# A change to a kernel

A Trainium2 kernel in Tile. Each change is traced through the code before it is run; then its result is given, and at the end why.

## The inputs

From the reference program:

~~~python
kernel_name = 'mk_conv_preact_d4_conv_nchw128_c5f77c'
~~~

The reference program's inputs, by name, type and shape:

~~~text
x: float32 [8, 128, 56, 56]
L0_conv_W_qkv: float32 [128, 384]
L0_conv_b_qkv: float32 [384]
L0_conv_lepe_w: float32 [128, 1, 3, 3]
L0_conv_lepe_b: float32 [128]
L0_conv_W_o: float32 [128, 128]
L0_conv_b_o: float32 [128]
L1_conv_gamma: float32 [128]
L1_conv_beta: float32 [128]
L1_conv_w_in: float32 [256, 128]
L1_conv_b_in: float32 [256]
L1_conv_w_ih: float32 [512, 256]
L1_conv_b_ih: float32 [512]
L1_conv_w_hh: float32 [512, 512]
L1_conv_b_hh: float32 [512]
L1_conv_w_out: float32 [128, 512]
L1_conv_b_out: float32 [128]
L2_conv_w3: float32 [128, 128, 3, 3]
L2_conv_w1: float32 [128, 128]
L2_conv_b: float32 [128, 128]
L3_conv_w1: float32 [128, 128, 3, 3]
L3_conv_w2: float32 [128, 128, 3, 3]
L3_conv_gamma1: float32 [128]
L3_conv_beta1: float32 [128]
L3_conv_mean1: float32 [128]
L3_conv_var1: float32 [128]
L3_conv_gamma2: float32 [128]
L3_conv_beta2: float32 [128]
L3_conv_mean2: float32 [128]
L3_conv_var2: float32 [128]
~~~

## The kernel

This version passes the check below. Parts that the changes do not touch are left out, as marked.

~~~python
import itertools
from contextlib import ExitStack
import ml_dtypes
import numpy as np
import concourse.bass as bass
import concourse.tile as tile
from concourse import mybir
from concourse._compat import with_exitstack
F32 = mybir.dt.float32
I32 = mybir.dt.int32
BF16 = mybir.dt.bfloat16
U32 = mybir.dt.uint32
# ... lines 13 to 15 left out
PSUM = bass.MemoryType.PSUM
P = 128
B = 8
HW = 56
NPX = HW * HW
NW = 7
WS = 8
NWIN = NW * NW
WPX = WS * WS
BLK = NW * WPX
NBLK = NPX // BLK
TOPK = 4
QSCALE = 128.0 ** -0.5
RIN, RH = 256, 512
KI, KH = RIN // P, RH // P
PW = HW + 2
EPS = 1e-5
NCH = 17
TC = 186
LEAD = NCH * TC - NPX
WARM = 56
CL = P // 4
# ... lines 38 to 40 left out
def conv_stack_kernel(ctx: ExitStack, tc: tile.TileContext, a: dict, out: bass.AP):
    nc = tc.nc
    const = ctx.enter_context(tc.tile_pool(name="const", bufs=1))
    xpool = ctx.enter_context(tc.tile_pool(name="x", bufs=1))
    small = ctx.enter_context(tc.tile_pool(name="small", bufs=2))
    dram = ctx.enter_context(tc.tile_pool(name="dram", bufs=1, space=bass.MemoryType.DRAM))
    X = xpool.tile([P, B, NPX], F32, name="X")
    xkeep = dram.tile([B, P, NPX], F32, name="xkeep")
    def load_const(name, shape, pool=None):
        t = (pool or const).tile(shape, F32, name=f"c_{name}", tag=f"c_{name}")
        nc.scalar.dma_start(t, a[name])
        return t
    def load_x(b, lo, hi, engine):
        cols = slice(lo * BLK, hi * BLK)
        engine.dma_start(X[:, b, cols], a["x"][b][:, cols])
    for lo, hi in ((0, 2), (2, 4), (4, 6), (6, 7)):
# ... lines 57 to 63 stand in the diff
    nc.vector.memset(eps, EPS)
    def inv_std(var, n, name):
        sd = small.tile([P, n], F32, name=f"sd_{name}", tag=f"sd{n}")
        nc.scalar.activation(sd, var, AF.Sqrt, bias=eps)
        r = small.tile([P, n], F32, name=f"r_{name}", tag=f"r{n}")
        nc.vector.reciprocal(r, sd)
        return sd, r
    def channel_stats(b, mv, name):
        st = small.tile([P, NBLK, 6], F32, name=f"st_{name}", tag="st")
        for i in range(NBLK):
            nc.vector.bn_stats(st[:, i, :], X[:, b, i * BLK : (i + 1) * BLK])
        nc.vector.bn_aggr(mv, st.rearrange("p i s -> p (i s)"))
    def group_stats(mean, var, n, psum, tag, name):
        pm = psum.tile([P, n], F32, name=f"pm_{name}", tag=tag)
        nc.tensor.matmul(pm, gavg, mean, start=True, stop=True)
        gm = small.tile([P, n], F32, name=f"gm_{name}", tag=f"gm{n}")
        nc.vector.tensor_copy(gm, pm)
        d = small.tile([P, n], F32, name=f"d_{name}", tag=f"d{n}")
        nc.vector.tensor_sub(d, mean, gm)
        e = small.tile([P, n], F32, name=f"e_{name}", tag=f"e{n}")
        nc.vector.tensor_mul(e, d, d)
        nc.vector.tensor_add(e, e, var)
        pv = psum.tile([P, n], F32, name=f"pv_{name}", tag=tag)
        nc.tensor.matmul(pv, gavg, e, start=True, stop=True)
        return gm, d, pv
    def group_norm(b, psum, tag, name, mv=None):
        if mv is None:
            mv = small.tile([P, 2], F32, name=f"mv_{name}", tag="mv")
            channel_stats(b, mv, name)
        gm, _, pv = group_stats(mv[:, 0:1], mv[:, 1:2], 1, psum, tag, name)
        _, r = inv_std(pv, 1, name)
        return gm, r
    keep = ctx.enter_context(tc.tile_pool(name="keep", bufs=1))
    broken = keep.tile([1, 1], I32, name="broken")
    bg = keep.tile([P, KH], F32, name="bg")
    held = keep.tile([P, KH * (NCH - 1) * B // 16], F32, name="held")
    between = ExitStack()
    samp = between.enter_context(tc.tile_pool(name="samp", bufs=2))
    with ExitStack() as l0:
        c0 = l0.enter_context(tc.tile_pool(name="c0", bufs=1))
        strip = l0.enter_context(tc.tile_pool(name="strip", bufs=2))
        win = l0.enter_context(tc.tile_pool(name="win", bufs=2))
        ps_s = l0.enter_context(tc.tile_pool(name="ps_s", bufs=1, space=PSUM))
        ps_t = l0.enter_context(tc.tile_pool(name="ps_t", bufs=1, space=PSUM))
        def load(name, shape, src, engine, dtype=F32):
# ... lines 109 to 115 left out
        for lo, hi in ((0, 4), (4, 7)):
# ... lines 117 to 127 left out
        RING = 6
        ring = c0.tile([P, 4 * RING + 1, P], F32, name="ring", tag="ring")
# ... lines 130 to 145 left out
        qs, ks, selrs, v3s, lepes, os_, st1, norms = {}, {}, {}, {}, {}, {}, {}, {}
# ... lines 147 to 151 left out
        def psum(shape, name, dtype=F32):
            pool, tag = begun[-1] if begun else next(banks)
            return pool.tile(shape, dtype, name=name, tag=tag)
        def store(wait, engine, dst, src):
# ... lines 156 to 159 left out
        def measure(b):
            st = norms[b] = {}
            mv = small.tile([P, 2], F32, name=f"mv0_{b}", tag="mv0", bufs=3)
            stt = small.tile([P, NBLK, 6], F32, name=f"st0_{b}", tag="st0", bufs=3)
            def stats(i):
                nc.vector.bn_stats(stt[:, i, :], X[:, b, i * BLK : (i + 1) * BLK])
                if i == NBLK - 1:
                    nc.vector.bn_aggr(mv, stt.rearrange("p i s -> p (i s)"))
            def mean_mm():
                st["pm"] = psum([P, 1], f"pm0_{b}")
                nc.tensor.matmul(st["pm"], gavg, mv[:, 0:1], start=True, stop=True)
            def mean_end():
                st["gm"] = small.tile([P, 1], F32, name=f"gm0_{b}", tag="gm0", bufs=4)
                nc.vector.tensor_copy(st["gm"], st["pm"])
                d = small.tile([P, 1], F32, name=f"d0_{b}", tag="d0")
                nc.vector.tensor_sub(d, mv[:, 0:1], st["gm"])
                st["e"] = small.tile([P, 1], F32, name=f"e0_{b}", tag="e0")
                nc.vector.tensor_mul(st["e"], d, d)
                nc.vector.tensor_add(st["e"], st["e"], mv[:, 1:2])
            def var_mm():
                st["pv"] = psum([P, 1], f"pv0_{b}")
                nc.tensor.matmul(st["pv"], gavg, st["e"], start=True, stop=True)
            def first_root():
                sd = small.tile([P, 1], F32, name="sd0", tag="sd1")
# ... lines 184 to 191 left out
                nc.vector.tensor_scalar(v, st["pv"], EPS, None, ALU.add)
# ... lines 193 to 201 left out
        def preparation(b):
            st = norms.pop(b)
            xm = samp.tile([P, NWIN], F32, name=f"xm_{b}", tag="xm", bufs=1)
            first = samp.tile([P, NWIN, WPX], F32, name="vp_first", tag="kT") if b == 0 else None
            kT = samp.tile([P, NWIN, WPX], F32, name=f"kT_{b}", tag="kT")
            ks[b] = kT
            def normalise(i, scalar=False):
                dst = xw[:, i * NW : (i + 1) * NW, :].rearrange("p j (u v) -> p j u v", v=WS)
                src = X[:, b, i * BLK : (i + 1) * BLK].rearrange("p (u j v) -> p j u v", u=WS, v=WS)
# ... lines 211 to 213 left out
                    nc.vector.tensor_scalar(dst, src, st["gm"], st["r"], ALU.subtract, ALU.mult)
# ... lines 215 to 217 left out
            def normal(i):
                normalise(i)
                sums(i)
# ... lines 221 to 351 left out
                nc.vector.scalar_tensor_tensor(X[:, b, cols], st["py"], bo, X[:, b, cols], ALU.add, ALU.add)
# ... lines 353 to 361 left out
        ET = mybir.EngineType
        known = {}
        landed = [tc.alloc_semaphore(f"landed{k}") for k in range(RING)]
# ... lines 365 to 395 left out
        def fetch(p, last=None):
            for W, t in itertools.product((2 * p, 2 * p + 1), range(TOPK)):
# ... lines 398 to 408 left out
                dma.then_inc(landed[W % RING], 16)
                tc.no_tile_sem_insts.add(dma.ins.name)
# ... lines 411 to 463 left out
        def values(p):
            s_ = pairs[p]
            flat = ring.rearrange("p s c -> p (s c)")
            for W in (2 * p, 2 * p + 1):
                nc.tensor.wait_ge(landed[W % RING], 16 * (TOPK - W % 2) * (W // RING + 1))
            po = s_["po"] = psum([P, 2, 2, WPX], f"po_{p}")
            for o in range(2):
                for h in range(2):
                    for c in range(2):
                        for g in range(4):
# ... lines 474 to 478 left out
                            tc.declare_no_dep(mm.ins, group=f"rows{2 * p + o}", reason="waits on landed")
# ... lines 480 to 482 left out
            t = s_["turned"] = win.tile([P, 2, 4, CL], F32, name=f"turned_{p}", tag="turned", bufs=1)
# ... lines 484 to 516 left out
        def job(ready, due, get, scalar=False, size=ONE, name=None, behind=()):
# ... lines 518 to 523 left out
        order.enter_context(tc.manual_schedule(engines={ET.PE, ET.Activation, ET.DVE, ET.Pool}))
        def warm(n, cols):
            t = psum([P, cols], "warm")
            zeros = vrow[0].rearrange("p u v -> p (u v)")
            for _ in range(n):
                nc.tensor.matmul(t, zeros[:, :P], zeros[:, :cols], start=True, stop=True)
# ... lines 530 to 532 left out
        stats, mean, var = made[measure, 0] = measure(0)
# ... lines 534 to 540 left out
        _, keys, image, pixels, means, route, normalise, sums = made[preparation, 0] = preparation(0)
# ... lines 542 to 630 left out
        for lo, hi, n, f in sorted(loose, key=lambda t: t[0]):
# ... lines 632 to 652 left out
        at = 2 + KI
# ... lines 654 to 670 left out
        def rest():
# ... lines 672 to 715 left out
    def warm(n, psum, tag):
        t = psum.tile([P, P], F32, name="warm", tag=tag)
        for _ in range(n):
            nc.tensor.matmul(t, gavg, gavg, start=True, stop=True)
    with ExitStack() as l1:
        c1 = l1.enter_context(tc.tile_pool(name="c1", bufs=1))
        pre = ExitStack()
        ps_1 = pre.enter_context(tc.tile_pool(name="ps_1", bufs=1, space=PSUM))
        whh, wih, win_t, wout = weights
        at = np.cumsum([0] + [n for _, n in VECTORS])
        gamma, beta, bin_, bih, bhh, bout = (vecs[:, lo:hi] for lo, hi in zip(at, at[1:]))
        borders = pre.enter_context(ExitStack())
        borders.enter_context(tc.manual_schedule(engines={mybir.EngineType.PE}))
# ... lines 729 to 735 left out
        gm, d, pv = group_stats(mean, var, B, ps_1, "pa", "l1")
        warm(14, ps_1, "pa")
        sd, r = inv_std(pv, B, "l1")
# ... lines 739 to 753 left out
        nc.vector.tensor_scalar(vb, vb, 1.0 / B, None, ALU.mult)
        sdb, rb = inv_std(vb, 1, "l1b")
        nc.scalar.activation(root, sdb, AF.Tanh)
        nc.vector.tensor_mul(rb, rb, gamma)
        scl = keep.tile([P, B], F32, name="scl")
        nc.vector.tensor_scalar(scl, r, rb, None, ALU.mult)
        pre.close()
        fast = ExitStack()
        row = fast.enter_context(tc.tile_pool(name="row", bufs=2))
        ps_r = fast.enter_context(tc.tile_pool(name="ps_r", bufs=1, space=PSUM))
        ps_a = fast.enter_context(tc.tile_pool(name="ps_a", bufs=1, space=PSUM))
        NC = NCH * B
        blocks = wih.rearrange("p k (f i c) -> p k i f c", i=2, c=P)
        mixed = c1.tile([P, 4, KH // 2, P], F32, name="mixed")
        nc.gpsimd.tensor_tensor(mixed[:, 0], blocks[:, 0, 1], blocks[:, 1, 1], ALU.add)
        nc.gpsimd.tensor_tensor(mixed[:, 1], mixed[:, 0], blocks[:, 0, 0], ALU.subtract)
        nc.gpsimd.tensor_tensor(mixed[:, 2], blocks[:, 0, 0], blocks[:, 0, 1], ALU.subtract)
        nc.gpsimd.tensor_tensor(mixed[:, 3], blocks[:, 1, 0], mixed[:, 1], ALU.subtract)
        def pieces(t):
            c = 0 if t >= LEAD else 1
            at = c * TC + t - LEAD
# ... lines 775 to 786 stand in the diff
        def known(s):
            return s - TC if s >= TC else None
        seam = row.tile([P, KH, NCH - 1, B], F32, name="seam", bufs=1)
        def centred(s):
            xn = row.tile([P, 2, NCH, B], F32, name=f"xn_{s}", tag="xn")
            for t in range(2):
                c, src = pieces(pixel(s) + t)
                if c:
                    nc.gpsimd.memset(xn[:, t, :c], 0.0)
                nc.gpsimd.tensor_tensor(
                    xn[:, t, c:], src,
                    ctr.rearrange("p (o b) -> p o b", o=1).broadcast_to((P, NCH - c, B)), ALU.subtract,
                )
                nc.gpsimd.tensor_tensor(
                    xn[:, t, c:], xn[:, t, c:],
                    scl.rearrange("p (o b) -> p o b", o=1).broadcast_to((P, NCH - c, B)), ALU.mult,
                )
            return xn
        def shrunk(s, xn):
            inp = row.tile([P, KI, 2, NC], F32, name=f"inp_{s}", tag="inp")
# ... lines 807 to 836 left out
        def gathered(s, f, q, g):
            (p1, p2, p6), (p7, p5, p3), p4 = (q[0][:, k] for k in range(3)), (q[1][:, k] for k in range(3)), q[2][:, 0]
            lo, hi = bg[:, 2 * f : 2 * f + 1], bg[:, 2 * f + 1 : 2 * f + 2]
# ... lines 840 to 848 left out
        def gates(s):
            return [row.tile([P, KH, NC], F32, name=f"g_{s + t}", tag="g", bufs=6) for t in range(2)]
# ... lines 851 to 854 left out
        def step(s, g, prev, hs):
            ps = [ps_r.tile([P, 2, NC], F32, name=f"ps_{s}_{f}", tag=f"ps{f}") for f in range(2)]
            def mm(f, ks):
# ... lines 858 to 865 left out
            def end(f, n):
                v = row.tile([P, 2, NC], F32, name=f"v_{s}_{f}", tag=f"v{f}")
                for i in range(0, 2, n):
                    to = hs[f][:, s % 2, i : i + n].rearrange("p k c b -> p k (c b)")
# ... lines 870 to 873 left out
                    nc.scalar.activation(to, x, AF.Tanh)
            if prev:
                for f in range(2):
                    mm(f, (0, 1))
            for f in range(2):
                if prev:
                    mm(f, (2, 3))
                end(f, 2 if f or known(s) is None else 1)
        def outputs(s, hs):
            po = ps_a.tile([P, 2, NCH, B], F32, name=f"po_{s}", tag="po")
            def part(ks):
                for k in ks:
                    nc.tensor.matmul(po, wout[:, k, :], hs[k // 2][:, :, k % 2], start=(k == 0), stop=(k == KH - 1))
            def end():
                part((2, 3))
                for t in range(2):
                    c, dst = pieces(pixel(s) + t)
                    nc.vector.scalar_tensor_tensor(dst, po[:, t, c:], bout, dst, ALU.add, ALU.add)
            return [lambda: part((0, 1)), end]
        with tc.manual_schedule(engines={ET.PE, ET.Activation, ET.DVE, ET.Pool}):
# ... lines 894 to 900 stand in the diff
            d, g = differences(0, inp), gates(0)
            gathered(0, 0, products(0, 0, inp, d), g)
            for s in range(0, END, 2):
                hs = [row.tile([P, 2, 2, NCH, B], F32, name=f"hs{f}_{s}", tag=f"hs{f}", bufs=3) for f in range(2)]
                more = s + 2 < FRESH
                if s >= FRESH:
# ... lines 907 to 921 left out
                if todo:
                    todo.pop(0)()
                if more:
                    gathered(s + 2, 0, products(s + 2, 0, inp, d), nxt)
                step(s + 1, g[1], hs, hs)
                if pixel(s) + 2 == LEAD and s >= WARM:
# ... lines 928 to 937 stand in the diff
                if s >= WARM:
                    todo = outputs(s, hs)
                if s + 2 == WARM:
                    first = [row.tile([P, 2, 2, NCH, B], F32, name=f"first{f}", tag=f"hs{f}", bufs=3) for f in range(2)]
                    for f in range(2):
                        nc.vector.tensor_copy(first[f][:, 1, :, 1:, :], hs[f][:, 1, :, : NCH - 1, :])
                        nc.gpsimd.memset(first[f][:, 1, :, 0, :], 0.0)
                        nc.gpsimd.tensor_copy(seam[:, 2 * f : 2 * f + 2], hs[f][:, 1, :, : NCH - 1, :])
# ... lines 946 to 955 stand in the diff
        nc.gpsimd.tensor_mul(seam, seam, seam)
        nc.gpsimd.tensor_scalar(seam, seam, SEAM * SEAM, None, ALU.is_le)
        part = seam.rearrange("p k c b -> p (k c b)")
        while part.shape[1] > held.shape[1]:
            half = part.shape[1] // 2
            out_ = part[:, :half] if half > held.shape[1] else held
            nc.gpsimd.tensor_tensor(out_, part[:, :half], part[:, half:], ALU.mult)
            part = out_
        nc.scalar.activation(root, prev[1][:, 1, 1, 0, 0:1], AF.Sqrt, bias=eps, scale=0.0)
        fast.close()
    between.close()
    def convolutions(held=None):
        with ExitStack() as l2:
            c2 = l2.enter_context(tc.tile_pool(name="c2", bufs=1))
            few = l2.enter_context(tc.tile_pool(name="few", bufs=2))
            ps_g = l2.enter_context(tc.tile_pool(name="ps_g", bufs=2, space=PSUM))
            def padded(pool, name, shape):
                p = pool.tile(shape, F32, name=name, tag=name)
                if len(shape) == 3:
                    nc.gpsimd.memset(p[:, 0:PW:PW - 1, :], 0.0)
                    nc.gpsimd.memset(p[:, :, 0:PW:PW - 1], 0.0)
                else:
                    nc.gpsimd.memset(p[:, :, 0:PW:PW - 1, :], 0.0)
                return p
            pad3 = padded(c2, "pad3", [P, PW, PW])
# ... lines 981 to 994 stand in the diff
            bnv = few.tile([P, 2, 4], F32, name="bnv")
            for k in range(2):
                for v, n in enumerate(("gamma", "beta", "mean", "var")):
                    nc.sync.dma_start(
                        bnv[:, k, v : v + 1], a[f"L3_conv_{n}{k + 1}"].rearrange("(p o) -> p o", o=1)
# ... lines 1000 to 1073 stand in the diff
                nc.vector.scalar_tensor_tensor(
                    X[:, b, cols], pcs.pop(n).rearrange("p u v -> p (u v)"), bsum, X[:, b, cols], ALU.add, ALU.add
                )
            def transformed(name):
                w = pool2.tile([P, 9, P], F32, name=f"t_{name}", tag="t")
                nc.sync.dma_start(w, a[name])
                u = c2.tile([P, 3, 6, P], F32, name=f"u_{name}", tag=f"u_{name}")
# ... lines 1081 to 1083 left out
                def first():
                    dve.tensor_scalar(at[:, 0], g[:, 0], 0.25, None, ALU.mult)
                    dve.tensor_copy(at[:, 5], g[:, 2])
                return u, [
                    first,
# ... lines 1089 to 1091 left out
                    lambda: dve.scalar_tensor_tensor(at[:, 4], g[:, 2], 4.0, g[:, 0], ALU.mult, ALU.add),
                    lambda: dve.scalar_tensor_tensor(at[:, 3], g[:, 1], 2.0, at[:, 4], ALU.mult, ALU.add),
# ... lines 1094 to 1097 left out
            def batch_norms():
                for k, (sc, sh) in enumerate(bn):
                    ga, be, me, va = (bnv[:, k, v : v + 1] for v in range(4))
                    sd = few.tile([P, 1], F32, name=f"sdb{k}", tag="sdb")
# ... lines 1102 to 1117 left out
            mv3 = few.tile([P, B, 2], F32, name="mv3", bufs=1)
            st3 = few.tile([P, NBLK, 6], F32, name="st3", bufs=1)
            def stats3(b, i):
                nc.vector.bn_stats(st3[:, i, :], X[:, b, i * BLK : (i + 1) * BLK])
                if i == NBLK - 1:
                    nc.vector.bn_aggr(mv3[:, b, :], st3.rearrange("p i s -> p (i s)"))
# ... lines 1124 to 1127 left out
            def scales(gm, sd, lo, hi):
                r, off = rs[:, lo:hi], offs[:, lo:hi]
                nc.vector.reciprocal(r, sd)
                nc.vector.tensor_tensor(off, gm, r, ALU.mult)
                nc.vector.tensor_scalar(off, off, -1.0, None, ALU.mult)
                nc.vector.tensor_scalar(shs[:, lo:hi], off, bn[1][1], None, ALU.add)
# ... lines 1134 to 1138 left out
            def six(dst, src, func, bias, scale):
                rows = lambda t: t.rearrange("p k (r t) -> p k r t", t=H4)
                nc.scalar.activation(dst[:, 1:5], src, func, bias=bias, scale=scale)
                to, of = rows(dst), rows(src)
                nc.scalar.activation(to[:, 0, :, 1:], of[:, 3, :, : H4 - 1], func, bias=bias, scale=scale)
                nc.scalar.activation(to[:, 5, :, : H4 - 1], of[:, 0, :, 1:], func, bias=bias, scale=scale)
            def part3(k):
                return parts3[k % 2][:, :, : (CUT[k + 1] - CUT[k]) * H4]
            def normal3(b, k):
                cols = slice((CUT[k] - 1) * HW, (CUT[k + 1] - 1) * HW)
                six(part3(k), X[:, b, cols].rearrange("p (x k) -> p k x", k=4), AF.Identity,
# ... lines 1150 to 1211 stand in the diff
                    if (b, i) == (1, 4):
                        batch_norms()
                    if i == 0 and b in (1, 3):
                        weights.append(transformed(f"w{(b + 1) // 2}c_t"))
                    if 1 <= b <= 4 and i >= 3:
                        for f in weights[-1][1][i - 3 + 4 * ((b - 1) % 2) :][:1]:
                            f()
            (ua, _), (ub, _) = weights
            p2.close()
            c3 = l2.enter_context(tc.tile_pool(name="c3", bufs=1))
            blk = l2.enter_context(tc.tile_pool(name="blk", bufs=2))
            ps_w = l2.enter_context(tc.tile_pool(name="ps_w", bufs=6, space=PSUM))
            va = padded(c3, "va", [P, 6, PW, H4])
            vb = padded(c3, "vb", [P, 6, PW, H4])
            edges = []
            for i in range(2):
# ... lines 1228 to 1230 left out
                edges.append(e)
# ... lines 1232 to 1252 left out
            def products(u, v, i, name):
                pc = []
                for pair in ((1, 3), (2, 4), (0, 5)):
                    bank = ps_w.tile([P, 2, 256], F32, name=f"{name}_{pair[0]}", tag="pw")[:, :, : RB * H4]
# ... lines 1257 to 1282 left out
            class Rest:
                def mean_mm(self):
                    self.pm = ps_g.tile([P, B - 1], F32, name="pm_rest", tag="pg")
                    nc.tensor.matmul(self.pm, gavg, mv3[:, 1:, 0], start=True, stop=True)
                def mean_end(self):
                    self.gm, self.e = (few.tile([P, B - 1], F32, name=f"{k}_rest", bufs=1) for k in "ge")
                    nc.vector.tensor_copy(self.gm, self.pm)
                    nc.vector.tensor_sub(self.e, mv3[:, 1:, 0], self.gm)
                    nc.vector.tensor_mul(self.e, self.e, self.e)
                    nc.vector.tensor_add(self.e, self.e, mv3[:, 1:, 1])
                def var_mm(self):
                    self.pv = ps_g.tile([P, B - 1], F32, name="pv_rest", tag="pg")
                    nc.tensor.matmul(self.pv, gavg, self.e, start=True, stop=True)
                def root(self):
                    sd = few.tile([P, B - 1], F32, name="sd_rest", bufs=1)
                    nc.scalar.activation(sd, self.pv, AF.Sqrt, bias=eps)
                    scales(self.gm, sd, 1, B)
# ... lines 1300 to 1306 left out
            def block(u, v, i, name, small=lambda: None, first=None):
# ... lines 1308 to 1311 left out
                if first:
                    settle(middle)
                    settle(waiting)
                    first()
# ... lines 1316 to 1318 left out
            def layer3(b, begin):
                more, rest = b + 1 < B, Rest()
                for i in range(NB):
                    name = f"pc3a_{b}_{i}"
                    small = {2: rest.mean_mm, 3: rest.var_mm}.get(i) if b == 0 else None
                    y = block(ua, va, i, name, small or (lambda: None), begin.get(i))
                    def relu(i=i, y=y, name=name):
                        mid = edges[i % 2]
                        six(mid, y, AF.Relu, bn[0][1], bn[0][0])
                        outer, inner, ends = column_sums(vb, 1 + i * RB, mid, name)
                        outer()
                        middle.append(inner)
# ... lines 1331 to 1337 stand in the diff
                        if i == 3:
                            behind.append(rest.root)
                for i in range(NB):
                    name = f"pc3b_{b}_{i}"
                    y = block(ub, vb, i, name)
                    def affine(i=i, y=y, name=name):
                        u = blk.tile([P, RB * H4, 4], F32, name=f"u_{name}", tag="u")
                        flat, cols = u.rearrange("p x k -> p (x k)"), slice(i * RB * HW, (i + 1) * RB * HW)
                        n = 1 if more or i + 1 < NB else 2
                        def part(h):
                            x = slice(h * (RB * H4 // n), (h + 1) * (RB * H4 // n))
                            nc.scalar.activation(
                                u[:, x], y[:, :, x].rearrange("p k x -> p x k"), AF.Identity,
                                bias=shs[:, b : b + 1], scale=bn[1][0],
                            )
                        def residual(h):
                            w = flat.shape[1] // n
                            f, x = flat[:, h * w : (h + 1) * w], X[:, b, cols][:, h * w : (h + 1) * w]
                            nc.vector.scalar_tensor_tensor(f, x, rs[:, b : b + 1], f, ALU.mult, ALU.add)
                            nc.vector.scalar_tensor_tensor(f, f, 0.0, x, ALU.max, ALU.add)
                            (nc.sync, nc.scalar)[h].dma_start(out[b][:, cols][:, h * w : (h + 1) * w], f)
                        for h in range(n):
                            part(h)
                            waiting.append(lambda h=h: residual(h))
                        if more:
# ... lines 1363 to 1365 left out
                            waiting.extend((inner, ends))
                    behind.append(affine)
            with ExitStack() as order:
                if held is not None:
                    order.enter_context(tc.manual_schedule(engines={ET.PE, ET.Activation, ET.DVE, ET.Pool}))
                for k in range(2):
                    outer, inner, ends = into_va("begin", k, nc.vector, True)
# ... lines 1373 to 1379 stand in the diff
                for fs in (behind, middle, waiting):
                    settle(fs)
    convolutions(held)
    flag = nc.values_load(broken[0:1, 0:1], min_val=0, max_val=1,
                          skip_runtime_bounds_check_because="the result of a comparison")
    with tc.If(flag > 0):
        for b in range(B):
            nc.sync.dma_start(X[:, b, :], xkeep[b])
        with ExitStack() as l1:
            c1 = l1.enter_context(tc.tile_pool(name="c1b", bufs=1))
            sequential_rnn(tc, a, X, c1, *rnn_weights(nc, c1, a), bine, bg, bout, ctr, scl)
# ... lines 1391 to 1401 left out
def sequential_rnn(tc, a, X, c1, win_t, wih, whh, wout, bine, bg, bout, ctr, scl):
    nc = tc.nc
    with ExitStack() as st:
        seq = st.enter_context(tc.tile_pool(name="seq", bufs=1))
        row = st.enter_context(tc.tile_pool(name="seqrow", bufs=2))
# ... lines 1407 to 1410 left out
def _sequential_rnn(tc, a, X, c1, row, ps_r, ps_h, ps_a, win_t, wih, whh, wout, bine, bg, bout, ctr, scl):
# ... lines 1412 to 1421 left out
    RB = HW * B
# ... lines 1423 to 1459 left out
    def outputs(off, h):
        u = next(uid)
        state = {}
        def mm(k):
# ... lines 1464 to 1472 left out
    def recur(i, between):
# ... lines 1474 to 1476 left out
        for t in range(HW):
            src, at = (hs[i], t - 1) if t else (hs[1 - i], HW - 1)
# ... lines 1479 to 1485 left out
            for f in range(2):
                part = row.tile([P, RH // 2], F32, name=f"part_{u}_{t}_{f}", tag=f"part{f}")
# ... lines 1488 to 1494 left out
            while todo and (len(between) - len(todo)) * every <= t:
# ... lines 1496 to 1498 left out
    def row_pair(off, last):
        recur(0, gate_inputs(off + HW, xg[1]))
        recur(1, outputs(off, hs[0]) + ([] if last else gate_inputs(off + 2 * HW, xg[0])))
        for step in outputs(off + HW, hs[1]):
# ... lines 1503 to 1505 left out
    npair = HW // 2
    with tc.For_i(0, npair - 1, 1) as i:
        row_pair(i * (2 * HW), False)
    row_pair((npair - 1) * 2 * HW, True)
ORDER = np.arange(P).reshape(CL, 4).T.reshape(P)
def _layouts(inputs):
    g = {k: np.asarray(v) for k, v in inputs.items()}
    ch = np.arange(P)
# ... lines 1514 to 1519 stand in the diff
        g["L0_conv_lepe_w"].reshape(4, CL, 3, 3).transpose(1, 3, 2, 0)
    )
    a = {
        "x": g["x"][:, ORDER].reshape(B, P, NPX),
        "lepe_d": lepe.reshape(3 * CL, 3, 4, CL),
        "w_in_t": g["L1_conv_w_in"].T[ORDER],
# ... lines 1526 to 1532 stand in the diff
        "ident": np.eye(P, dtype=ml_dtypes.bfloat16),
        "gavg": (ORDER[:, None] // 4 == ORDER[None, :] // 4).astype(one) / one(4),
        "hmask": (ch[:, None] // 16 % 2 == np.arange(2)[None, :]).astype(one),
        "hsum": (ch[:, None] % 32 == np.arange(B)[None, :]).astype(one),
        "m1": (~same).astype(one),
    }
    for name in ("b_qkv", "lepe_b"):
# ... lines 1540 to 1551 left out
    return {k: np.ascontiguousarray(v) for k, v in a.items()}
# ... lines 1553 to 1566 left out
~~~

## The check

Each version is built for the chip and then run in the instruction-level simulator with its race detector on. The run must end, and the outputs must be finite and agree with the reference within bounds. A version can fail by a data race, a semaphore race, a deadlock, NaN or inf, wrong values, a read of memory that it has not written, or a refusal by the build. The simulator fills memory that was never written with NaN and refuses most reads of bytes that still belong to an earlier tile. Tile gives a tile its slot at its first write; tiles of one tag take their slots in the order in which the code first writes them, while other ready work may be reordered; a deadlock over slots is found when the kernel is built.

## Change 1, to the kernel above

~~~diff
--- before.py
+++ after.py
@@ -57,7 +57,7 @@
         load_x(0, lo, hi, nc.sync)
     gavg = load_const("gavg", [P, P])
     mv1 = const.tile([P, B, 2], F32, name="mv1")
-    st2 = const.tile([P, 8, 6], F32, name="st2")
+    st2 = const.tile([P, B, 8, 6], F32, name="st2")
     root = const.tile([P, 1], F32, name="root")
     vecs = const.tile([P, 14], F32, name="vecs")
     eps = const.tile([P, 1], F32, name="eps")
@@ -775,12 +775,15 @@
             return c, X[:, :, at : at + (NCH - 1 - c) * TC + 1 : TC].rearrange("p b c -> p c b")
         CHUNK = 32
         cuts = list(range(0, TC, CHUNK)) + [TC]
-        own_, rest = X[:, 0, : TC - LEAD], X[:, 0, TC - LEAD :].rearrange("p (c t) -> p c t", t=TC)
-        tiles = [rest[:, :, lo:hi] for lo, hi in zip(cuts, cuts[1:])]
-        tiles.insert(-1, own_[:, : cuts[-2] - LEAD])
-        tiles.append(own_[:, cuts[-2] - LEAD :])
-        def stats(j):
-            nc.vector.bn_stats(st2[:, j, :], tiles[j])
+        SPANS = len(cuts) + 1
+        def stats(b, j):
+            own_, rest = X[:, b, : TC - LEAD], X[:, b, TC - LEAD :].rearrange("p (c t) -> p c t", t=TC)
+            if j in (SPANS - 3, SPANS - 1):
+                part = own_[:, : cuts[-2] - LEAD] if j == SPANS - 3 else own_[:, cuts[-2] - LEAD :]
+            else:
+                k = j - (j == SPANS - 2)
+                part = rest[:, :, cuts[k] : cuts[k + 1]]
+            nc.vector.bn_stats(st2[:, b, j, :], part)
         kept = dram.tile([WARM, P, KH, NCH, B], F32, name="kept")
         def pixel(s):
             return TC - WARM + s if s < WARM else s - WARM
@@ -894,7 +897,7 @@
             END = WARM + TC
             FRESH = TC
             prev, todo = None, []
-            done = cuts[1:-1]
+            done, known_ = cuts[1:-1], []
             xn = centred(0)
             inp = shrunk(0, xn)
             xn = centred(2)
@@ -928,10 +931,12 @@
                     for f in range(2):
                         nc.gpsimd.memset(hs[f][:, 1, :, 0, :], 0.0)
                 if done and s >= WARM and pixel(s) > done[0] + 1:
-                    stats(len(cuts) - 2 - len(done))
-                    if len(done) == 1:
-                        stats(len(cuts) - 2)
+                    spans = [len(cuts) - 2 - len(done)] + [SPANS - 3] * (len(done) == 1)
+                    known_.extend((b, j) for b in range(B) for j in spans)
                     done.pop(0)
+                for b, j in known_[: 1 if len(done) else 2]:
+                    stats(b, j)
+                del known_[: 1 if len(done) else 2]
                 prev = hs
                 if more:
                     g = nxt
@@ -946,10 +951,9 @@
                     prev = first
             for part in todo:
                 part()
-            assert not done and len(tiles) <= 8
-            for j in range(len(tiles) - 2, len(tiles)):
-                stats(j)
-        known = st2[:, : len(tiles), :]
+            assert not done and not known_ and SPANS == 8
+            for j in range(SPANS - 2, SPANS):
+                stats(0, j)
         for f in range(2):
             part = seam[:, 2 * f : 2 * f + 2]
             nc.gpsimd.tensor_sub(part, prev[f][:, 1, :, : NCH - 1, :], part)
@@ -981,14 +985,13 @@
             p2 = ExitStack()
             pool2 = p2.enter_context(tc.tile_pool(name="pool2", bufs=1))
             ps_c = p2.enter_context(tc.tile_pool(name="ps_c", bufs=4, space=PSUM))
+            turned = [padded(pool2, f"turned{j}", [P, PW, PW]) for j in range(3)]
             pads = [pad3, padded(pool2, "pad2", [P, PW, PW])]
-            g3 = pool2.tile([3 * CL, 4, PW * PW], F32, name="g3")
-            w3 = pool2.tile([3 * CL, 3, 4, CL], F32, name="w3")
+            w1, m1, wm = (pool2.tile([P, P], F32, name=n) for n in ("w1", "m1", "wm"))
+            for t, n in ((w1, "w1_t"), (m1, "m1"), (wm, "w3_m")):
+                nc.sync.dma_start(t, a[n])
+            w3 = pool2.tile([P, 2, 4, CL], F32, name="w3")
             nc.sync.dma_start(w3, a["w3_c"])
-            w1 = pool2.tile([P, P], F32, name="w1")
-            nc.sync.dma_start(w1, a["w1_t"])
-            m1 = pool2.tile([P, P], F32, name="m1")
-            nc.sync.dma_start(m1, a["m1"])
             bmat = pool2.tile([P, P], F32, name="bmat")
             nc.sync.dma_start(bmat, a["L2_conv_b"])
             bsum = few.tile([P, 1], F32, name="bsum")
@@ -1000,74 +1003,104 @@
                     )
             bns = few.tile([P, 2, 2], F32, name="bns")
             bn = [(bns[:, k, 0:1], bns[:, k, 1:2]) for k in range(2)]
-            rows3 = g3.rearrange("p r (u v) -> p r u v", v=PW)
-            CH = (0, 10, 18, 34, 50, PW)
-            class Norm:
-                def __init__(self, b, name, st=None):
-                    self.b, self.name = b, name
-                    self.mv = few.tile([P, 2], F32, name=f"mv_{name}", tag="mv2", bufs=3)
-                    self.st = few.tile([P, NBLK, 6], F32, name=f"st_{name}", tag="st2") if st is None else st
-                    self.known = st is not None
-                def stats(self, i):
-                    if not self.known:
-                        nc.vector.bn_stats(self.st[:, i, :], X[:, self.b, i * BLK : (i + 1) * BLK])
-                    if i == NBLK - 1:
-                        nc.vector.bn_aggr(self.mv, self.st.rearrange("p i s -> p (i s)"))
+            gm2, rs2, of2 = (few.tile([P, B], F32, name=n, bufs=1) for n in ("gm2", "rs2", "of2"))
+            class Groups:
+                def __init__(self, mv, gm, name):
+                    self.mv, self.gm, self.name, self.n = mv, gm, name, mv.shape[1]
+                def small(self, kind):
+                    return few.tile([P, self.n], F32, name=f"{kind}_{self.name}", tag=f"{kind}_{self.name}", bufs=1)
                 def mean_mm(self):
-                    self.pm = ps_g.tile([P, 1], F32, name=f"pm_{self.name}", tag="pg")
-                    nc.tensor.matmul(self.pm, gavg, self.mv[:, 0:1], start=True, stop=True)
+                    self.pm = ps_g.tile([P, self.n], F32, name=f"pm_{self.name}", tag="pg")
+                    nc.tensor.matmul(self.pm, gavg, self.mv[:, :, 0], start=True, stop=True)
                 def mean_end(self):
-                    self.gm = few.tile([P, 1], F32, name=f"gm_{self.name}", tag="gm2")
                     nc.vector.tensor_copy(self.gm, self.pm)
-                    self.e = few.tile([P, 1], F32, name=f"e_{self.name}", tag="e2")
-                    nc.vector.tensor_sub(self.e, self.mv[:, 0:1], self.gm)
+                    self.e = self.small("e")
+                    nc.vector.tensor_sub(self.e, self.mv[:, :, 0], self.gm)
                     nc.vector.tensor_mul(self.e, self.e, self.e)
-                    nc.vector.tensor_add(self.e, self.e, self.mv[:, 1:2])
+                    nc.vector.tensor_add(self.e, self.e, self.mv[:, :, 1])
                 def var_mm(self):
-                    self.pv = ps_g.tile([P, 1], F32, name=f"pv_{self.name}", tag="pg")
+                    self.pv = ps_g.tile([P, self.n], F32, name=f"pv_{self.name}", tag="pg")
                     nc.tensor.matmul(self.pv, gavg, self.e, start=True, stop=True)
                 def root(self):
-                    self.sd = few.tile([P, 1], F32, name=f"sd_{self.name}", tag="sd2")
+                    self.sd = self.small("sd")
                     nc.scalar.activation(self.sd, self.pv, AF.Sqrt, bias=eps)
+            class Norms(Groups):
+                def __init__(self, lo, hi):
+                    self.lo, self.hi = lo, hi
+                    mv = few.tile([P, hi - lo, 2], F32, name=f"mv_l2_{lo}", tag=f"mv_l2_{lo}", bufs=1)
+                    super().__init__(mv, gm2[:, lo:hi], f"l2_{lo}")
+                def stats(self, b):
+                    if held is None:
+                        st = few.tile([P, NBLK, 6], F32, name=f"st_l2_{b}", tag="st2")
+                        for i in range(NBLK):
+                            nc.vector.bn_stats(st[:, i, :], X[:, b, i * BLK : (i + 1) * BLK])
+                    else:
+                        st = st2[:, b]
+                        for j in range(SPANS - 2, SPANS) if b else ():
+                            stats(b, j)
+                    nc.vector.bn_aggr(self.mv[:, b - self.lo], st.rearrange("p i s -> p (i s)"))
                 def invert(self):
-                    self.r = few.tile([P, 1], F32, name=f"r_{self.name}", tag="r2")
-                    nc.vector.reciprocal(self.r, self.sd)
-                def normal(self, cs):
-                    if cs[0] == 0:
-                        self.invert()
-                    lo, hi = max(CH[cs[0]], 1), min(CH[cs[-1] + 1], PW - 1)
-                    nc.vector.tensor_scalar(
-                        pads[self.b % 2][:, lo:hi, 1 : 1 + HW],
-                        X[:, self.b, (lo - 1) * HW : (hi - 1) * HW].rearrange("p (u v) -> p u v", v=HW),
-                        self.gm, self.r, ALU.subtract, ALU.mult,
-                    )
-            def spread(b, c):
-                flat = pads[b % 2].rearrange("p u v -> p (u v)")
-                lo, hi = CH[c] * PW, CH[c + 1] * PW
-                for r in range(4):
-                    for k in range(3):
-                        n = hi - lo - k
-                        dst = g3[k * CL : (k + 1) * CL, r, lo : lo + n]
-                        src = flat[r * CL : (r + 1) * CL, lo + k : lo + k + n]
-                        if r == k:
-                            nc.scalar.copy(dst, src)
-                        else:
-                            (nc.sync, nc.gpsimd)[(r + k) % 2].dma_start(dst, src)
+                    at = slice(self.lo, self.hi)
+                    nc.vector.reciprocal(rs2[:, at], self.sd)
+                    nc.vector.scalar_tensor_tensor(of2[:, at], self.gm, -1.0, rs2[:, at], ALU.mult, ALU.mult)
+            CHUNKS = ((0, 18), (18, 34), (34, 50), (50, PW))
+            BEGIN = ((0, 10), (10, 18), *CHUNKS[1:])
+            def inside(b, rows):
+                lo, hi = max(rows[0], 1), min(rows[1], PW - 1)
+                return lo, hi, X[:, b, (lo - 1) * HW : (hi - 1) * HW].rearrange("p (u v) -> p u v", v=HW)
+            def plain(b, rows, scalar=True):
+                lo, hi, x = inside(b, rows)
+                dst = pads[b % 2][:, lo:hi, 1 : 1 + HW]
+                if scalar:
+                    nc.scalar.activation(dst, x, AF.Identity, bias=of2[:, b : b + 1], scale=rs2[:, b : b + 1])
+                else:
+                    nc.vector.tensor_scalar(dst, x, gm2[:, b : b + 1], rs2[:, b : b + 1], ALU.subtract, ALU.mult)
+            def swapped(b, rows, h):
+                lo, hi, x = inside(b, rows)
+                to, of = slice(64 * h, 64 * h + 64), slice(64 - 64 * h, 128 - 64 * h)
+                nc.scalar.activation(
+                    turned[1][to, lo:hi, 1 : 1 + HW], x[of], AF.Identity,
+                    bias=of2[of, b : b + 1], scale=rs2[of, b : b + 1],
+                )
+            def shifted2(b, rows, k, direct=False):
+                lo, hi, x = inside(b, rows)
+                for j in (0, 2):
+                    c = (k + 1 + j) % 4
+                    to, of = slice(k * CL, (k + 1) * CL), slice(c * CL, (c + 1) * CL)
+                    if direct:
+                        nc.vector.tensor_scalar(
+                            turned[j][to, lo:hi, 1 : 1 + HW], x[of],
+                            gm2[of, b : b + 1], rs2[of, b : b + 1], ALU.subtract, ALU.mult,
+                        )
+                    else:
+                        (nc.sync, nc.gpsimd)[j // 2].dma_start(
+                            turned[j][to, rows[0] : rows[1], :], pads[b % 2][of, rows[0] : rows[1], :]
+                        )
             pcs = {}
-            def within(n):
-                i = n % NBLK
-                pcs[n] = ps_c.tile([P, WS, HW], F32, name=f"pc2_{n}", tag="pc")
-                for dy in range(3):
-                    for r in range(4):
-                        nc.tensor.matmul(
-                            pcs[n][r * CL : (r + 1) * CL], w3[:, dy, r, :],
-                            rows3[:, r, i * WS + dy : i * WS + dy + WS, :HW], start=(dy == 0), stop=False,
-                        )
-            def between(n):
-                b, i = divmod(n, NBLK)
-                nc.tensor.matmul(
-                    pcs[n], w1, pads[b % 2][:, 1 + i * WS : 1 + (i + 1) * WS, 1 : 1 + HW], start=False, stop=True
-                )
+            RING = [(y, x) for y in range(3) for x in range(3) if (y, x) != (1, 1)]
+            ROWS = 4
+            def taps(t):
+                for part in range(3):
+                    for k in range(ROWS):
+                        n = t - k
+                        if not 0 <= n < B * NBLK:
+                            continue
+                        b, i = divmod(n, NBLK)
+                        if part == k == 0:
+                            pcs[n] = ps_c.tile([P, WS, HW], F32, name=f"pc2_{n}", tag="pc")
+                        own = slice(k * CL, (k + 1) * CL)
+                        for c in range(4):
+                            if part == 0:
+                                w, src, y, x = w1[own, c * CL : (c + 1) * CL], pads[b % 2], 1, 1
+                            else:
+                                w, (y, x) = w3[own, part - 1, c, :], RING[2 * k + part - 1]
+                                src = pads[b % 2] if c == k else turned[(c - k - 1) % 4]
+                            nc.tensor.matmul(
+                                pcs[n][c * CL : (c + 1) * CL], w,
+                                src[own, i * WS + y : (i + 1) * WS + y, x : x + HW],
+                                start=(k == 0 and part == 0), stop=(k == ROWS - 1 and part == 2),
+                                skip_group_check=True,
+                            )
             def add(n):
                 b, i = divmod(n, NBLK)
                 cols = slice(i * BLK, (i + 1) * BLK)
@@ -1150,62 +1183,85 @@
                     offs[:, b : b + 1], rs[:, b : b + 1])
             ET = mybir.EngineType
             weights, verdict = [], None
-            norms = [Norm(0, "l2_0", known if held is not None else None), Norm(1, "l2_1")]
+            first, second, others = Norms(0, 1), Norms(1, 2), Norms(2, B)
+            few3 = Groups(mv3[:, 0:1, :], few.tile([P, 1], F32, name="gm3", bufs=1), "l3_0")
+            LAST = B * NBLK - 4
             with ExitStack() as order:
                 if held is not None:
                     order.enter_context(tc.manual_schedule(engines={ET.PE, ET.Activation, ET.DVE, ET.Pool}))
-                for i in range(NBLK):
-                    norms[0].stats(i)
+                first.stats(0)
                 warm(8, ps_g, "pg")
-                norms[0].mean_mm()
-                norms[0].mean_end()
-                norms[0].var_mm()
+                first.mean_mm()
+                first.mean_end()
+                first.var_mm()
                 warm(26, ps_g, "pg")
-                norms[1].stats(0)
-                norms[0].root()
-                for c in range(5):
-                    norms[0].normal([c])
-                    spread(0, c)
                 nc.vector.tensor_mul(w1, w1, m1)
+                nc.vector.tensor_mul(m1, wm, m1)
+                nc.vector.tensor_sub(wm, wm, m1)
+                nc.vector.tensor_add(w1, w1, wm)
+                first.root()
+                first.invert()
+                for n, rows in enumerate(BEGIN):
+                    plain(0, rows, False)
+                    swapped(0, rows, 0)
+                    if n < 2:
+                        shifted2(0, rows, 0, True)
+                    swapped(0, rows, 1)
                 nc.vector.tensor_reduce(bsum, bmat, AX.X, ALU.add)
-                for i in range(1, NBLK):
-                    norms[1].stats(i)
-                for n in range(B * NBLK):
-                    b, i = divmod(n, NBLK)
-                    if i == 0 and b + 2 <= B:
-                        norms.append(Norm((b + 2) % B, f"l2_{b + 2}"))
-                    then = norms[b + 1]
-                    within(n)
-                    if i == 1:
-                        then.mean_mm()
-                        then.mean_end()
-                    if i == 2:
-                        then.var_mm()
-                        then.root()
-                    if n % 2:
-                        between(n - 1)
-                        between(n)
-                        add(n - 1)
+                starts = (0, 1, 2, 4, 6)
+                for _, n, k in sorted((starts[n] + k, n, k) for n in range(5) for k in range(4)):
+                    if n > 1 or k:
+                        shifted2(0, BEGIN[n], k)
+                second.stats(1)
+                for t in range(B * NBLK + ROWS - 1):
+                    b, i = divmod(t, NBLK)
+                    taps(t)
+                    if t == 0:
+                        second.mean_mm()
+                        second.mean_end()
+                    if t == 1:
+                        second.var_mm()
+                        second.root()
+                        second.invert()
+                    if t < 6:
+                        others.stats(2 + t)
+                    if t == 6:
+                        others.mean_mm()
+                        others.mean_end()
+                    if t == 7:
+                        others.var_mm()
+                        others.root()
+                        others.invert()
+                    n = t - ROWS + 1
+                    if n >= 0:
                         add(n)
-                    if i == 3 and b + 1 < B:
-                        then.normal([0, 1])
-                        then.normal([2])
-                        then.normal([3, 4])
-                    if b + 1 == B and i == 2:
+                    if 0 < n <= LAST:
+                        stats3(*divmod(n - 1, NBLK))
+                    for to in (b, b + 1):
+                        if not 1 <= to < B:
+                            continue
+                        at = t - NBLK * (to - 1)
+                        if 2 <= at <= 5:
+                            plain(to, CHUNKS[at - 2])
+                        for rows, i0, free in zip(CHUNKS, (0, 2, 4, 6), (2, 4, 6, 6)):
+                            for h in range(2):
+                                if at == free + 1 + 2 * h:
+                                    swapped(to, rows, h)
+                            if free <= at < free + 4:
+                                shifted2(to, rows, at - free)
+                    if (b, i) == (B - 2, 3):
+                        few3.mean_mm()
+                        few3.mean_end()
+                    if (b, i) == (B - 2, 4):
+                        few3.var_mm()
+                        few3.root()
+                        scales(few3.gm, few3.sd, 0, 1)
+                    if (b, i) == (B - 1, 3):
                         for part in parts3:
                             nc.gpsimd.memset(part[:, 0, 0 :: H4], 0.0)
                             nc.gpsimd.memset(part[:, 5, H4 - 1 :: H4], 0.0)
-                    if b + 1 == B and i == 3:
-                        scales(then.gm, then.sd, 0, 1)
-                    if b + 1 == B and i in (4, 5):
+                    if b == B - 1 and i in (4, 5):
                         normal3(0, i - 4)
-                    if b + 1 < B:
-                        for c in {3: (0, 1), 4: (2,), 6: (3, 4)}.get(i, ()):
-                            spread(b + 1, c)
-                    if b + 2 <= B:
-                        norms[b + 2].stats(i)
-                    if b >= 2 and n + 1 < B * NBLK:
-                        stats3(b - 1, i)
                     if held is not None and b == 1 and i in (3, 5):
                         verdict = verdict or judge()
                         verdict[i == 5]()
@@ -1331,7 +1387,7 @@
                         waiting.append(ends)
                     behind.append(relu)
                     if b == 0:
-                        for k in {0: range(4), 1: range(4, NBLK)}.get(i, ()):
+                        for k in {0: range(LAST % NBLK, NBLK)}.get(i, ()):
                             stats3(B - 1, k)
                         if i == 2:
                             rest.mean_end()
@@ -1373,7 +1429,6 @@
                     for f in (inner, outer, ends):
                         f()
                     normal3(0, k + 2)
-                stats3(B - 2, NBLK - 1)
                 begin = {k - 2: lambda k=k: [f() for f in into_va("begin", k)] for k in (2, 3)}
                 for b in range(B):
                     layer3(b, {} if b else begin)
@@ -1514,6 +1569,7 @@
     one = np.float32
     same = ORDER[:, None] % 4 == ORDER[None, :] % 4
     conv = lambda w: w[ORDER][:, ORDER].transpose(1, 2, 3, 0).reshape(P, 9, P)
+    ring = [n for n in range(9) if n != 4]
     w3 = conv(g["L2_conv_w3"]).reshape(4, CL, 3, 3, 4, CL)
     lepe = np.zeros((3, CL, 3, 4, CL), one)
     lepe[:, np.arange(CL), :, :, np.arange(CL)] = (
@@ -1526,7 +1582,9 @@
         "w_ih_t": g["L1_conv_w_ih"].T,
         "w_hh_t": g["L1_conv_w_hh"].T,
         "w_out_t": g["L1_conv_w_out"].T[:, ORDER],
-        "w3_c": np.stack([w3[r, :, :, :, r, :] for r in range(4)]).transpose(3, 1, 2, 0, 4).reshape(3 * CL, 3, 4, CL),
+        "w3_c": np.stack([w3[r, :, :, :, r, :] for r in range(4)]).reshape(4, CL, 9, CL)[:, :, ring]
+        .reshape(4, CL, 4, 2, CL).transpose(2, 1, 3, 0, 4).reshape(P, 2, 4, CL),
+        "w3_m": conv(g["L2_conv_w3"])[:, 4],
         "w1_t": g["L2_conv_w1"].T[ORDER][:, ORDER],
         "w1c_t": conv(g["L3_conv_w1"]),
         "w2c_t": conv(g["L3_conv_w2"]),
~~~

### Trace

1. Hunks in order.
- `st2` grows from [P,8,6] to [P,B,8,6].
- `stats(b, j)` is per sample; `SPANS = len(cuts)+1`.
- `known_` queues (b, j) pairs, drained in the RNN loop.
- The tail `stats(0, j)` and the assert change; the `known` AP goes.
- pool2: `g3` goes; three `turned` pads, `wm`, and `w3` [P,2,4,CL] arrive.
- `Groups`/`Norms`, `plain`, `swapped`, `shifted2`, `taps` (row-tiled matmuls into tag "pc") replace `Norm`, `spread`, `within`, `between`.
- The schedule loop over t, with `LAST = 52`.
- `stats3` calls move.
- Host layouts `w3_c`, `w3_m`.

2. Spans. cuts = [0,32,64,96,128,160,186], SPANS = 8, LEAD = 26. j=0..4 take `rest` columns up to 160, j=5 takes `own_[:, :134]`, j=6 gives k=5 (160:186), j=7 takes `own_[:, 134:160]`. This equals the old tile order. The largest span is 16×32 = 512 elements.

3. Does `known_` drain before the assert? pixel = s−56. done[0]=32 pops at pixel 34; 8 items leave one per trip over pixels 34..48. Pops at 66, 98 and 130 behave alike. At pixel 162 spans = [4, 5], 16 items, `done` is empty, two leave per trip, finished at pixel 176, below 184. The trigger `pixel(s) > done[0] + 1` is unchanged, so those X columns are final. j=6,7 come from the tail for b=0 and from `Norms.stats` for b≥1. All eight rows of `st2[:, b]` are written before `bn_aggr`. In the fallback call (`held is None`) a fresh `st` is used.

4. pool2 space. Removed `g3`: 4×3364×4 = 53,824 B. Added `turned`: 3×13,456 = 40,368 B, plus `wm` 512 B. The pool shrinks. `const` grows by 1,344 B for the whole kernel; the layer 0 total cannot be formed, as those lines are left out.

5. Mapping of `turned`. `taps` reads `turned[(c-k-1)%4][own k]` as channels of quadrant c. `shifted2` writes `turned[j][k]` from c = (k+1+j)%4, which agrees for j=0,2. `swapped` moves partitions by 64, c = (k+2)%4, which agrees for j=1. Weights: `w3_c[k*CL+ci, part, r, co]` is tap ring[2k+part] of group r, and `RING[2*k+part-1]` with `w3[own, part-1, c]` selects the same tap. The centre tap goes into `w1` as `w1*m1 + wm − wm*m1`; `m1` is overwritten only after its first use. The arithmetic matches.

6. Timing of the rewrite of `turned`. Row k handles n = t−k. For sample `to`, quadrant k first reads at at = 7+k. The old sample's quadrant k reads block i at at = i+k. Chunk 0 (rows 0–17) is read by i=2 (rows 16–25) at the latest, at at = 2+k; `shifted2` writes it at at = 2+k, after `taps(t)` in program order. Chunk 2 (34–49) is read by i=6 at the latest, at 6+k, and written at 6+k. Chunk 3 likewise. `swapped` h=0 (k=0,1) writes chunk 0 at at=3, h=1 at at=5; last old reads are 3 and 4. Chunk 3, h=1, is written at at=9 and first needed much later. `for to in (b, b+1)` covers at 0..13. `plain` of chunk m at at = m+2 precedes `shifted2` of that chunk at 2m+2 or 6; `pads[to%2]` was last read by sample to−2 at at=2, inside `taps` before `plain`. Program order holds throughout.

7. Norm results before use. `plain(1, ..)` at t=2 follows `second.invert()` at t=1. `plain(2, ..)` at at=2 is t=9, after `others.invert()` at t=7. `others.stats(2..7)` read X[b] before `add(7b)` at t=7b+3. `stats3` covers blocks 0..51 in the loop, and `range(3, 7)` covers 52..55. `few3` at b=6 reads `mv3[:, 0]`, written at n=7. No early read here.

8. PSUM accumulation in `taps`. A "pc" tile is [P, 8, 56] fp32, 1,792 B, one bank. Live tiles at trip t: n = t−3..t, four, with `bufs=4`; `add(t-3)` releases before `taps(t+1)` allocates. Banks: 4 + 2 of `ps_g`. `start=(k == 0 and part == 0)` is set on all four c, each in its own quadrant, so no first_mm clears another group. Each quadrant gets 12 matmuls, stop on k=3, part 2. The written-bits are right.

9. Do different row tiles write one bank unordered? The Trainium skill, "PSUM — Partial Sum Buffer", says different row tiles must not access one bank at the same time, that software must synchronise them, and that such writes raised collisions. Within one `taps(t)` each k writes a different n, so a different bank: (k0,n=t), (k1,t−1), (k2,t−2), (k3,t−3). That skew closes the case inside a call. Across calls: tile n=0 is written in `taps(0)` by row tile 0 (partitions 0–31), parts 0..2, c=0..3. `taps(1)` issues part 0, k=0 into `pcs[1]` (four matmuls), then part 0, k=1 into `pcs[0]` from partitions 32–63. So bank `pcs[0]`, all four quadrants, passes from row tile 0 to row tile 1 with four `taps` matmuls between. In steady state, bank n's last row-0 writes (part 2, k=0 of `taps(n)`) and first row-1 writes (part 0, k=1 of `taps(n+1)`) are separated by 12+4 = 16 matmuls; the handover k→k+1 is always 16 apart.

10. What orders the handover? Two TensorE writes get queue order only under Tile, with no semaphore, and no printed line adds a PE wait. The Trainium skill, "TensorE: Matmul & The Clock Gate", says matmuls start and end in program order, while those on different row and column tiles overlap with starts about 4 ns apart. Ending in order does not mean the earlier has ended when the later starts. Could an intervening matmul close it? Each matmul occupies array tile (row k, column c). In `taps(n+1)`, part 0, k=0, c runs on tile (0,c), the same tile as the last row-0 write into bank n quadrant c, and it needs new weights in that row group. It streams after that write, and the row-1 write to bank n starts later in program order. That gives a physical argument that the streams follow one another, but no semaphore; drain of the earlier write may overlap, and the Trainium skill does not state that an intervening matmul is a fence. An incidental cross-engine wait exists: `taps(t+1)`'s first matmul takes the slot freed by `add(t-3)`, which waits for part 2, k=3 of `taps(t)`, the last matmul of that call. From t=3 on this orders the whole of `taps(t)` before `taps(t+1)`. For t=0,1,2 the slots are free and no `add` exists. Between `taps(0)` and `taps(1)` sits `second.mean_mm`, a full-array matmul waiting only on the vector engine's `bn_aggr`, which does not follow `taps(0)`. At t=1, `var_mm` waits on `mean_end`, which follows `mean_mm`, hence `taps(0)` only. At the tail, t=56..58 allocate nothing, so `taps(57)` row 2 writes bank 55 after `taps(56)` row 1 with no wait: only part 2, k=2,3 (8 matmuls) lie between, and no same-row fence beyond those.

11. Operand legality. `swapped` shifts 64 partitions on ScalarE and direct `shifted2` shifts quadrants on VectorE, with pointer scalars starting where the input starts. Matmul operands share partitions `own`. DMAs are SBUF to SBUF, no cast.

12. Weighing. Values, indices and initialisation close. The open item is the row-tile handover on one bank at t=0→1, 1→2 and the tail, which no semaphore orders. The forecast is a PSUM bank conflict, first on `pcs[0]`, with a real chance that queue order with intervening matmuls is accepted.

Verdict before the run: it fails with a data race (chance of passing: 42 in 100).

### Result

The version failed with a data race.

~~~text
PsumBankConflict: PSUM bank conflict (core 0): PE WRITE(pc2_0_47104) and the earlier PE WRITE(pc2_0_47104) both use PSUM bank 2, partitions 0-31, and nothing orders them: the earlier instruction is PE instruction #20264 and engine PE is only synchronized with PE instructions through #20229. PSUM collision: two Tensor Engine matmuls from different row tiles (stationary operands at SBUF partitions 0 and 32, tiling mode 32x32) write the same PSUM bank quadrant (partitions 0-31 and 0-31) without ordering. The PE array runs different row tiles of one tiling mode concurrently; on trn2 this is NRT error 1004 (PSUM_COLLISION) at 4 or more fp32 columns per matmul and silently wrong sums at 1-2 columns.
Prior Instruction I-47113 :  PE Matmult out=[dt.float32@pc2_0_47104_set:[[448, 32], [1, 448]]] in=[dt.float32@pad3_46935_set+1:[[3364, 32], [58, 8], [1, 56]], dt.float32@w3_46962_set+128:[[256, 32], [1, 32]]] start_tensor_calc=False stop_tensor_calc=False tile_size=(32, 32) tile_position=(0, 0) 
Current Instruction I-47132 :  PE Matmult out=[dt.float32@pc2_0_47104_set:[[448, 32], [1, 448]]] in=[dt.float32@pad3_46935_set+107707:[[3364, 32], [58, 8], [1, 56]], dt.float32@w1_46956_set+4096:[[128, 32], [1, 32]]] start_tensor_calc=False stop_tensor_calc=False tile_size=(32, 32) tile_position=(32, 0) 
~~~

## Trying a fix

Steps 9 and 10 found this: instruction I-47113 (`w3`, row tile 0) and I-47132 (`w1`, row tile 32) both write `pc2_0`, and PE is synchronized only through #20229. A repair can make PE wait before trips 1 to 3 and 56 to 58, where `taps` inherits no wait from `add`.

~~~diff
--- before.py
+++ after.py
@@ -1080,4 +1080,10 @@
             RING = [(y, x) for y in range(3) for x in range(3) if (y, x) != (1, 1)]
             ROWS = 4
+            token = few.tile([P, 1], F32, name="token", bufs=1)
+            def handover():
+                t = ps_g.tile([P, 1], F32, name="hand", tag="pg")
+                nc.tensor.matmul(t, gavg, gavg[:, 0:1], start=True, stop=True)
+                nc.vector.tensor_copy(token, t)
+                nc.tensor.matmul(t, gavg, token, start=True, stop=True)
             def taps(t):
                 for part in range(3):
@@ -1216,4 +1222,6 @@
                 for t in range(B * NBLK + ROWS - 1):
                     b, i = divmod(t, NBLK)
+                    if 1 <= t < ROWS or t >= B * NBLK:
+                        handover()
                     taps(t)
                     if t == 0:
~~~

The first matmul of `handover` follows the previous `taps`; VectorE copies its result, and the second matmul waits for that copy, so PE passes each open handover synchronized. Trips 4 to 55 keep the wait through `add`. PSUM stays at six banks and `token` adds 4 B per partition before padding. The "pg" rotation shows no cycle. The fallback call has no manual schedule and stays exposed if it runs; a hidden fault elsewhere is the remaining risk. Chance of passing: 82 in 100.

The patched version passed the check.

The pass shows that the check accepts a PE wait at the six open trip boundaries; the patched version was not run on a chip. The patch cures the fault for the main call. It makes PE wait for VectorE at those boundaries and leaves both row tiles and skew as they were. The fallback call of `convolutions` is on lines left out here; with `held` left at None it enters no `manual_schedule`, so its matmul order, and with it the protection by `handover` and `add`, is unproven.

## Why change 1 failed

The check's message gives the rule: different row tiles of one tiling mode may not write one PSUM bank quadrant unless TensorE has synchronised past the earlier write. Queue order does not count. Before the change, the stationary operands of `within` and `between` all started at partition 0, so no bank passed between row tiles. Whether the seven `taps` matmuls between the two writes prevent an overlap on a chip is not run.

The trace in hindsight. Steps 9 and 10 decided it, naming `pcs[0]` passing from row tile 0 to row tile 1 without a semaphore. The result settles step 10's doubt for the checker: neither intervening matmuls nor the queued `mean_mm` count as ordering.

Step 9's "the handover k→k+1 is always 16 apart" holds only in the steady state that its sentence names: at the start, 0→1 in `taps(1)` has 4 `taps` matmuls between, as that step also says, and 1→2 in `taps(2)` has 8.

Step 12's list of open handovers leaves out t=2→3: `taps(3)` also takes a free slot, and no PE wait printed after `taps(2)` orders its writes before those of `taps(3)`. The patch guards that trip as well.

Step 10's "From t=3 on this orders the whole of `taps(t)` before `taps(t+1)`" ends with the last allocation, at t=55, as its account of the tail implies. The failing run stopped before the tail, so that conflict was not run; the patched version guards those trips too.

To carry over. When a change lets matmuls from different row tiles of one tiling mode write one PSUM bank quadrant, check every handover of that quadrant between row tiles for a wait that synchronises TensorE past the earlier write, including the first and last trips where no slot wait occurs.
